# Parallel transformer block: grouped-query ALiBi attention, quantised linear branch, residual input

A Trainium2 kernel in raw Bass, and a series of changes to it. Each change is traced through the code, then its result is given.

The kernel normalises 64 tiles of 128 tokens, makes queries, keys and values, and adds an int8-weight linear branch, a projected attention result and the input. Queries and keys are split into three bfloat16 parts and stored to `parts_dram`; 64 units (batch and key-value head) read them back as row sets, which give each query's maximum, and column sets, which give the exponentials. After a prologue over eleven tiles, each unit runs sixteen slots in which the Tensor, Vector and Scalar engines, with Pool beside them, interleave attention for one unit and, where there is one, preparation of a later tile and projection of an earlier one. All ordering between engines and transfers is by counted semaphores. The row scores alternate between two `ps_row` buffers, while most other matrix results share the single bank `ps_work`.

## The inputs

The reference program's inputs, by name, type and shape:

~~~text
L0_attn_x: float32 [8, 1024, 256]
L0_attn_Wq: float32 [256, 256]
L0_attn_Wk: float32 [128, 256]
L0_attn_Wv: float32 [128, 256]
L0_attn_Wo: float32 [256, 256]
L0_attn_bo: float32 [256]
L0_ffn_weight_q: int8 [256, 256]
L0_ffn_weight_scale: float32 [256]
L0_ffn_bias: float32 [256]
~~~

## The kernel

This version passes the check below.

~~~python
from contextlib import ExitStack
import numpy as np
import concourse.bass as bass
import concourse.mybir as mybir
from concourse.alu_op_type import AluOpType as ALU
F32 = mybir.dt.float32
BF16 = mybir.dt.bfloat16
I8 = mybir.dt.int8
I32 = mybir.dt.int32
ACT = mybir.ActivationFunctionType
AX_X = mybir.AxisListType.X
P = 128
BATCH, SEQ, EMBED = 8, 1024, 256
HEADS, KV_HEADS, HEAD_DIM = 16, 8, 16
GROUP = HEADS // KV_HEADS
TOKENS = BATCH * SEQ
TILES = TOKENS // P
UNITS = BATCH * KV_HEADS
BLOCKS = SEQ // P
HALF = SEQ // 2
EC = EMBED // P
PARTS = 3
QK_CHUNKS = 3
PAIRS = ((3, 0, 0, 0, 1), (2, 1, 0, 0, 1), (1, 2, 0, 0, 0))
SPLIT_ROWS = sum(p[0] for p in PAIRS) * HEAD_DIM
ALIBI_ROWS = 3 * BLOCKS
ROW_K = SPLIT_ROWS + ALIBI_ROWS
MAX_ROWS = 2
COL_K = ROW_K + MAX_ROWS
V_COLS = 32
LN_EPS = 1e-5
Q_EPS = 1e-6
Q_MAX = 127.0
ROUND = 12582912.0
SCALE = HEAD_DIM ** -0.5
PREP_AHEAD = 11
FIRST_TILES = 9
BULK_TILES = 10
OUT_BEHIND = 9
RING = 32
ATT_RING = 16
PBUFS = 4
SLOTS = 2 * BLOCKS
ROW_SET = 3 + 1 + GROUP * 3 + 1
COL_SET = ROW_SET + GROUP * MAX_ROWS
def alibi_rows():
    tok = np.arange(SEQ)
    block, inside = tok // P, tok % P
    onehot = (block[None, :] == np.arange(BLOCKS)[:, None]).astype(np.float64)
    far = np.arange(BLOCKS)[:, None] - block[None, :]
    q = np.stack([2.0 ** -(1 + e) * np.concatenate([onehot, onehot, onehot * inside])
                  for e in range(GROUP)], 1)
    one = np.concatenate([-float(P) * abs(far), np.sign(far) * inside[None, :], -np.sign(far) * 1.0])
    k = np.stack([np.concatenate([4.0 ** -g * one, np.ones((MAX_ROWS, SEQ))])
                  for g in range(KV_HEADS)])
    dist = -abs(np.arange(P)[:, None] - np.arange(P)[None, :]).astype(np.float64)
    d = np.stack([np.concatenate([2.0 ** -(GROUP * g + e + 1) * dist for e in range(GROUP)], 1)
                  for g in range(KV_HEADS)])
    return [a.astype(np.dtype("bfloat16")) for a in (q, k, d)]
def build(nc, x, wqk_t, wv_t, wo_t, w8_t, w_scale, bias_attn, bias_lin, q_alibi, k_alibi, diag,
          eye, parts_dram, out):
    ctx = ExitStack()
    with ctx:
        def sb(name, shape, dt=F32):
            return ctx.enter_context(nc.sbuf_tensor(name, shape, dt))
        def sem(name):
            return ctx.enter_context(nc.semaphore(name))
        wqk = sb("wqk", [P, EC, QK_CHUNKS * P])
        wv = sb("wv", [P, EC, P])
        wo = sb("wo", [P, EC, EMBED])
        w8_words = sb("w8_words", [P, EC, EMBED // 4], I32)
        w8 = sb("w8", [P, EC, EMBED], BF16)
        wscale = sb("wscale", [P, EMBED])
        bias = sb("bias", [P, EMBED])
        bias2 = sb("bias2", [P, EMBED])
        eye_f = sb("eye_f", [P, P])
        eye_b = sb("eye_b", [P, P], BF16)
        half_pow = sb("half_pow", [P, 1])
        base = sb("base", [P, RING, EMBED])
        stats = sb("stats", [P, 2, 6])
        mean_var = sb("mean_var", [P, 2, 2])
        rstd = sb("rstd", [P, 2, 2])
        xn = sb("xn", [P, 2, EMBED])
        amax = sb("amax", [P, 2, 1])
        xscale = sb("xscale", [P, 2, 1])
        xinv = sb("xinv", [P, 2, 1])
        xclip = sb("xclip", [P, EMBED])
        xround = sb("xround", [P, EMBED])
        xq = sb("xq", [P, 2, EMBED], BF16)
        xn_t = sb("xn_t", [P, EC, P])
        xq_t = sb("xq_t", [P, EC, P], BF16)
        rest = sb("rest", [P, 2, QK_CHUNKS * P])
        parts = sb("parts", [P, 2, PARTS, QK_CHUNKS * P], BF16)
        lin = sb("lin", [P, 2, EMBED])
        v_all = sb("v_all", [P, RING, P])
        k_row = sb("k_row", [P, 2, SEQ], BF16)
        q_row = sb("q_row", [P, 2, GROUP, SEQ], BF16)
        d_row = sb("d_row", [P, 2, GROUP * P], BF16)
        k_col = sb("k_col", [P, 2, SEQ], BF16)
        q_col = sb("q_col", [P, 2, GROUP, SEQ], BF16)
        d_col = sb("d_col", [P, 2, GROUP * P], BF16)
        v_unit = sb("v_unit", [P, 2, BLOCKS, V_COLS])
        row_max = sb("row_max", [P, 2, BLOCKS])
        neg_max = sb("neg_max", [P, 2, MAX_ROWS * BLOCKS], BF16)
        neg_max_t = sb("neg_max_t", [MAX_ROWS * BLOCKS, 2, P], BF16)
        probs = sb("probs", [P, PBUFS, GROUP, SEQ])
        pv_out = sb("pv_out", [P, HALF])
        rsum = sb("rsum", [P, 4, 4])
        att = sb("att", [P, ATT_RING, EMBED])
        att_tile = sb("att_tile", [P, 2, EMBED])
        att_t = sb("att_t", [P, 2, EC, P])
        out_tile = sb("out_tile", [P, 2, EMBED])
        ps_row = [ctx.enter_context(nc.psum_tensor(f"ps_row{i}", [P, SEQ], F32)) for i in range(2)]
        ps_col = [ctx.enter_context(nc.psum_tensor(f"ps_col{i}", [P, HALF], F32)) for i in range(2)]
        ps_pv = ctx.enter_context(nc.psum_tensor("ps_pv", [P, HALF], F32))
        ps_work = ctx.enter_context(nc.psum_tensor("ps_work", [P, HALF], F32))
        early = [(ps_row[i][:, 0:HALF], ps_row[i][:, HALF:SEQ]) for i in range(2)]
        work = (ps_work[:, :], ps_work[:, :])
        consts_loaded = sem("consts_loaded")
        alibi_loaded = sem("alibi_loaded")
        consts_made = sem("consts_made")
        w8_ready = sem("w8_ready")
        first_x_loaded = [sem(f"first_x_loaded{i}") for i in range(2)]
        x_loaded = sem("x_loaded")
        stats_ready = sem("stats_ready")
        rstd_ready = sem("rstd_ready")
        xn_ready = sem("xn_ready")
        xscale_ready = sem("xscale_ready")
        xq_ready = sem("xq_ready")
        xn_turned = sem("xn_turned")
        xn_t_ready = sem("xn_t_ready")
        qkv_made = sem("qkv_made")
        v_kept = sem("v_kept")
        high_ready = sem("high_ready")
        rest_ready = sem("rest_ready")
        middle_ready = sem("middle_ready")
        low_ready = sem("low_ready")
        parts_stored = sem("parts_stored")
        xq_turned = sem("xq_turned")
        xq_t_ready = sem("xq_t_ready")
        lin_made = sem("lin_made")
        lin_scaled = sem("lin_scaled")
        base_ready = sem("base_ready")
        row_set_loaded = [sem(f"row_set_loaded{i}") for i in range(2)]
        col_set_loaded = [sem(f"col_set_loaded{i}") for i in range(2)]
        v_unit_ready = sem("v_unit_ready")
        row_scores = sem("row_scores")
        row_max_found = sem("row_max_found")
        max_split = sem("max_split")
        max_turned = sem("max_turned")
        max_t_ready = sem("max_t_ready")
        col_scores = sem("col_scores")
        exp_done = sem("exp_done")
        pv_done = sem("pv_done")
        pv_copied = sem("pv_copied")
        pv_turned = sem("pv_turned")
        rsum_ready = sem("rsum_ready")
        att_normed = sem("att_normed")
        att_tile_ready = sem("att_tile_ready")
        att_turned = sem("att_turned")
        att_t_ready = sem("att_t_ready")
        projected = sem("projected")
        out_ready = sem("out_ready")
        out_stored = [sem(f"out_stored{i}") for i in range(2)]
        CONSTS = 16 * 8
        ALIBI = 16 * 2
        def wait(eng, s, value):
            if isinstance(value, int) and value <= 0:
                return
            eng.wait_ge(s, value)
        def wait_apart(eng, s, value):
            if isinstance(value, int) and value <= 0:
                return
            if not isinstance(value, int):
                eng.wait_ge(consts_loaded, CONSTS)
            eng.wait_ge(s, value)
        SEGMENTS = [
            (0, 1, True, False, False, 2, True),
            (1, OUT_BEHIND, True, True, False, 2, True),
            (OUT_BEHIND, UNITS - PREP_AHEAD, True, True, True, 2, True),
            (UNITS - PREP_AHEAD, UNITS - 3, False, True, True, 2, True),
            (UNITS - 3, UNITS - 2, False, True, True, 2, False),
            (UNITS - 2, UNITS - 1, False, True, True, 1, False),
            (UNITS - 1, UNITS, False, True, True, 0, False),
        ]
        def run_units(eng, unit):
            for first, end, prep, prev, proj, row_heads, row_set in SEGMENTS:
                flags = dict(prep=prep, prev=prev, proj=proj, row_heads=row_heads, row_set=row_set)
                if end - first == 1:
                    unit(first, first % 2, flags)
                else:
                    assert (end - first) % 2 == 0
                    with eng.Fori(first, end - 1, 2) as u0:
                        for j in range(2):
                            unit(u0 + j, (first + j) % 2, flags)
        def staggered(eng, first, end, step):
            step(first, None, first % 2)
            step(first + 1, first, (first + 1) % 2)
            with eng.Fori(first + 2, end - 2, 2) as t0:
                for j in range(2):
                    step(t0 + j, t0 + j - 1, (first + j) % 2)
            step(end - 1, end - 2, (end - 1) % 2)
            step(None, end - 1, end % 2)
        def bank_half(block):
            return block // (BLOCKS // 2), (block % (BLOCKS // 2)) * P
        block = ctx.enter_context(nc.Block())
        @block.sync
        def _(sp):
            def load_x(t):
                sp.dma_start(base[:, bass.ds(t % RING, 1), :].rearrange("p a d -> p (a d)"),
                             x[bass.ds(t * P, P), :]).then_inc(x_loaded, 16)
            def store_parts(t, par):
                wait_apart(sp, parts_stored, 16 * QK_CHUNKS * t)
                wait_apart(sp, low_ready, t + 1)
                for c in range(QK_CHUNKS):
                    sp.dma_start(parts_dram[c * P:(c + 1) * P, :, bass.ds(t * P, P)],
                                 parts[:, par, :, c * P:(c + 1) * P]).then_inc(parts_stored, 16)
            def load_set(u, k_dst, q_dst, d_dst, k_rows, done):
                g, tok = u % KV_HEADS, (u // KV_HEADS) * SEQ
                def rows(dst, feature, pick):
                    at = 0
                    for n, q_part, q_step, k_part, k_step in PAIRS:
                        part, step = (q_part, q_step) if pick == "q" else (k_part, k_step)
                        src = parts_dram[bass.ds(feature, HEAD_DIM), part:part + (n if step else 1),
                                         bass.ds(tok, SEQ)]
                        if not step:
                            src = src.broadcast_to([HEAD_DIM, n, SEQ])
                        sp.dma_start(dst[at:at + n * HEAD_DIM, :], src).then_inc(done, 16)
                        at += n * HEAD_DIM
                rows(k_dst, HEADS * HEAD_DIM + g * HEAD_DIM, "k")
                for e in range(GROUP):
                    rows(q_dst[:, e, :], (g * GROUP + e) * HEAD_DIM, "q")
                sp.dma_start(k_dst[SPLIT_ROWS:k_rows, :],
                             k_alibi[bass.ds(g, 1), 0:k_rows - SPLIT_ROWS, :].rearrange(
                                 "a r s -> (a r) s")).then_inc(done, 16)
                sp.dma_start(d_dst, diag[bass.ds(g, 1), :, :].rearrange(
                    "a p n -> (a p) n")).then_inc(done, 16)
            def load_row_set(u, par):
                load_set(u, k_row[:, par, :], q_row[:, par, :, :], d_row[:, par, :], ROW_K,
                         row_set_loaded[par])
            def load_col_set(u, par):
                load_set(u, k_col[:, par, :], q_col[:, par, :, :], d_col[:, par, :], COL_K,
                         col_set_loaded[par])
            def place_max(u, par, e):
                wait_apart(sp, max_t_ready, GROUP * u + e + 1)
                for m in range(MAX_ROWS):
                    sp.dma_start(q_col[ROW_K + m:ROW_K + m + 1, par, e, :].rearrange(
                        "p (a r) -> p a r", a=BLOCKS),
                        neg_max_t[m * BLOCKS:(m + 1) * BLOCKS, e, :]).then_inc(
                            col_set_loaded[par], 16)
            sp.dma_start(base[:, 0, :], x[0:P, :]).then_inc(first_x_loaded[0], 16)
            sp.dma_start(eye_f[:, :], eye).then_inc(consts_loaded, 16)
            sp.dma_start(base[:, 1:BULK_TILES, :],
                         x[P:BULK_TILES * P, :].rearrange("(t p) d -> p t d", p=P)).then_inc(
                             first_x_loaded[1], 16)
            for dst, src in ((wqk, wqk_t), (wv, wv_t), (w8_words, w8_t), (wo, wo_t)):
                sp.dma_start(dst[:, :, :], src.rearrange("(c p) n -> p c n", p=P)).then_inc(
                    consts_loaded, 16)
            for dst, src in ((wscale, w_scale), (bias, bias_attn), (bias2, bias_lin)):
                sp.dma_start(dst[:, :], src.unsqueeze(0).broadcast_to([P, EMBED])).then_inc(
                    consts_loaded, 16)
            load_x(BULK_TILES)
            for dst in (q_row, q_col):
                sp.dma_start(dst[SPLIT_ROWS:ROW_K, :, :, :].rearrange("r s e n -> r s (e n)"),
                             q_alibi.rearrange("r e n -> r (e n)").unsqueeze(1).broadcast_to(
                                 [ALIBI_ROWS, 2, GROUP * SEQ])).then_inc(alibi_loaded, 16)
            def next_x(t):
                wait_apart(sp, x_loaded, 16 * (t - BULK_TILES))
                load_x(t)
            store_parts(0, 0)
            with sp.Fori(1, BLOCKS - 2, 2) as t0:
                for j in range(2):
                    store_parts(t0 + j, (1 + j) % 2)
            store_parts(BLOCKS - 1, (BLOCKS - 1) % 2)
            sp.wait_ge(parts_stored, 16 * QK_CHUNKS * BLOCKS)
            load_row_set(0, 0)
            store_parts(8, 0)
            load_row_set(1, 1)
            load_col_set(0, 0)
            store_parts(9, 1)
            place_max(0, 0, 0)
            store_parts(10, 0)
            place_max(0, 0, 1)
            sp.wait_ge(row_scores, GROUP * BLOCKS)
            load_row_set(2, 0)
            def unit(u, par, f):
                if f["prep"]:
                    if f["proj"]:
                        wait_apart(sp, out_ready, u - OUT_BEHIND)
                    next_x(u + PREP_AHEAD)
                not_last = not (isinstance(u, int) and u == UNITS - 1)
                if not_last:
                    wait_apart(sp, col_scores, 2 * SLOTS * u)
                    load_col_set(u + 1, 1 - par)
                    place_max(u + 1, 1 - par, 0)
                if f["proj"]:
                    store_out(u - OUT_BEHIND, (par + OUT_BEHIND) % 2)
                if not_last:
                    place_max(u + 1, 1 - par, 1)
                if f["row_set"]:
                    wait_apart(sp, row_scores, BLOCKS * GROUP * (u + 2))
                    wait_apart(sp, parts_stored,
                               16 * QK_CHUNKS * (u + PREP_AHEAD if f["prep"] else TILES))
                    load_row_set(u + 3, 1 - par)
                if f["prep"]:
                    store_parts(u + PREP_AHEAD, (par + PREP_AHEAD) % 2)
            def store_out(t, par):
                wait_apart(sp, out_ready, t + 1)
                sp.dma_start(out[bass.ds(t * P, P), :], out_tile[:, par, :]).then_inc(
                    out_stored[par], 16)
            run_units(sp, unit)
            first = TILES - OUT_BEHIND
            with sp.Fori(first, TILES - 2, 2) as t0:
                for j in range(2):
                    store_out(t0 + j, (first + j) % 2)
            store_out(TILES - 1, (TILES - 1) % 2)
            for s in out_stored:
                wait_apart(sp, s, 16 * TILES // 2)
        @block.gpsimd
        def _(pool):
            pool.memset(half_pow[:, :], -0.5).then_inc(consts_made, 1)
            pool.memset(v_unit[:, :, :, HEAD_DIM + 1:V_COLS], 0.0).then_inc(consts_made, 1)
            pool.memset(v_unit[:, :, :, HEAD_DIM:HEAD_DIM + 1], 1.0).then_inc(consts_made, 1)
            pool.wait_ge(consts_loaded, CONSTS)
            pool.wait_ge(consts_made, 3)
            pool.tensor_tensor(bias[:, :], bias[:, :], bias2[:, :], ALU.add).then_inc(consts_made, 1)
            pool.wait_ge(consts_made, 4)
            def find_rstd(t, par):
                wait_apart(pool, stats_ready, 2 * (t + 1))
                wait_apart(pool, xn_ready, t - 1)
                pool.tensor_scalar(rstd[:, par, 0:1], mean_var[:, par, 1:2], LN_EPS, 1.0, ALU.add,
                                   ALU.mult).then_inc(rstd_ready, 1)
                wait_apart(pool, rstd_ready, 2 * t + 1)
                pool.tensor_tensor(rstd[:, par, 1:2], rstd[:, par, 0:1], half_pow[:, :],
                                   ALU.pow).then_inc(rstd_ready, 1)
            def find_low(t, par):
                wait_apart(pool, middle_ready, t + 1)
                pool.tensor_tensor(parts[:, par, 2, :], rest[:, par, :], parts[:, par, 1, :],
                                   ALU.subtract).then_inc(low_ready, 1)
            def add_linear(t, par):
                here = base[:, bass.ds(t % RING, 1), :].rearrange("p a d -> p (a d)")
                wait_apart(pool, lin_scaled, t + 1)
                pool.tensor_tensor(here, here, bias[:, :], ALU.add).then_inc(base_ready, 1)
                wait_apart(pool, base_ready, 2 * t + 1)
                pool.tensor_tensor(here, here, lin[:, par, :], ALU.add).then_inc(base_ready, 1)
            def gather_v(u, par):
                wait_apart(pool, pv_done, BLOCKS * (u - 1))
                src = v_all[:, bass.ds((u // KV_HEADS) % (RING // BLOCKS) * BLOCKS, BLOCKS),
                            bass.ds(u % KV_HEADS * HEAD_DIM, HEAD_DIM)]
                pool.tensor_copy(v_unit[:, par, :, 0:HEAD_DIM], src).then_inc(v_unit_ready, 1)
            def take_att(t, par):
                pool.tensor_copy(att_tile[:, par, :], att[:, bass.ds(t % ATT_RING, 1), :].rearrange(
                    "p a d -> p (a d)")).then_inc(att_tile_ready, 1)
            find_rstd(0, 0)
            find_rstd(1, 1)
            def first_step(new, old, par):
                if new is not None and not (isinstance(new, int) and new + 1 < 2):
                    find_rstd(new + 1, 1 - par)
                if old is not None:
                    find_low(old, 1 - par)
                    add_linear(old, 1 - par)
            staggered(pool, 0, FIRST_TILES, first_step)
            for t in range(FIRST_TILES, PREP_AHEAD):
                if t > FIRST_TILES:
                    find_rstd(t, t % 2)
                find_low(t, t % 2)
                add_linear(t, t % 2)
            gather_v(0, 0)
            def unit(u, par, f):
                t, tpar = u + PREP_AHEAD, (par + PREP_AHEAD) % 2
                if f["proj"]:
                    wait_apart(pool, att_normed, GROUP * (u - 1))
                    wait_apart(pool, att_turned, u - OUT_BEHIND)
                    take_att(u - OUT_BEHIND, (par + OUT_BEHIND) % 2)
                if not (isinstance(u, int) and u == UNITS - 1):
                    wait_apart(pool, v_kept, u + PREP_AHEAD if f["prep"] else TILES)
                    gather_v(u + 1, 1 - par)
                if f["prep"]:
                    find_rstd(t, tpar)
                    find_low(t, tpar)
                    add_linear(t, tpar)
            run_units(pool, unit)
            def last_step(new, old, par):
                if new is not None:
                    wait_apart(pool, att_normed, GROUP * UNITS)
                    wait_apart(pool, att_turned, new - 1)
                    take_att(new, par)
            staggered(pool, TILES - OUT_BEHIND, TILES, last_step)
        @block.vector
        def _(dve):
            def x_at(t):
                return base[:, bass.ds(t % RING, 1), :].rearrange("p a d -> p (a d)")
            def find_stats(t, par):
                wait(dve, rstd_ready, 2 * (t - 1))
                dve.bn_stats(stats[:, par, :], x_at(t)).then_inc(stats_ready, 1)
                wait_apart(dve, stats_ready, 2 * t + 1)
                dve.bn_aggr(mean_var[:, par, :], stats[:, par, :]).then_inc(stats_ready, 1)
            def normalise(t, par):
                dve.wait_ge(stats_ready, 2 * t + 2)
                dve.wait_ge(rstd_ready, 2 * (t + 1))
                wait(dve, xq_ready, 3 * (t - 1))
                wait(dve, xn_turned, t - 1)
                dve.tensor_scalar(xn[:, par, :], x_at(t), mean_var[:, par, 0:1], rstd[:, par, 1:2],
                                  ALU.subtract, ALU.mult).then_inc(xn_ready, 1)
            def find_scale(t, par):
                dve.wait_ge(xn_ready, t + 1)
                wait(dve, lin_scaled, t - 1)
                dve.tensor_reduce(amax[:, par, :], xn[:, par, :], AX_X, ALU.max,
                                  apply_absolute_value=True).then_inc(xscale_ready, 1)
                dve.wait_ge(xscale_ready, 3 * t + 1)
                dve.tensor_scalar(xscale[:, par, :], amax[:, par, :], Q_EPS, 1.0 / Q_MAX, ALU.max,
                                  ALU.mult).then_inc(xscale_ready, 1)
                dve.wait_ge(xscale_ready, 3 * t + 2)
                dve.reciprocal(xinv[:, par, :], xscale[:, par, :]).then_inc(xscale_ready, 1)
            def quantise(t, par):
                dve.wait_ge(xscale_ready, 3 * (t + 1))
                wait(dve, xq_ready, 3 * t)
                dve.tensor_scalar(xclip[:, :], xn[:, par, :], xinv[:, par, :], Q_MAX, ALU.mult,
                                  ALU.min).then_inc(xq_ready, 1)
                dve.wait_ge(xq_ready, 3 * t + 1)
                dve.tensor_scalar(xround[:, :], xclip[:, :], -Q_MAX - 1, ROUND, ALU.max,
                                  ALU.add).then_inc(xq_ready, 1)
                dve.wait_ge(xq_ready, 3 * t + 2)
                wait(dve, xq_turned, t - 1)
                dve.tensor_scalar(xq[:, par, :], xround[:, :], -ROUND, None,
                                  ALU.add).then_inc(xq_ready, 1)
            def find_rest(t, par, bank):
                dve.wait_ge(high_ready, t + 1)
                wait(dve, low_ready, t - 1)
                dve.tensor_tensor(rest[:, par, :], bank[:, 0:QK_CHUNKS * P], parts[:, par, 0, :],
                                  ALU.subtract).then_inc(rest_ready, 1)
                dve.wait_ge(rest_ready, t + 1)
                dve.tensor_copy(parts[:, par, 1, :], rest[:, par, :]).then_inc(middle_ready, 1)
            def scale_lin(t, par, bank):
                dve.wait_ge(lin_made, t + 1)
                wait(dve, base_ready, 2 * (t - 1))
                dve.scalar_tensor_tensor(out=lin[:, par, :], in0=bank[:, 0:EMBED],
                                         scalar=xscale[:, par, :], in1=wscale[:, :], op0=ALU.mult,
                                         op1=ALU.mult).then_inc(lin_scaled, 1)
            dve.wait_ge(first_x_loaded[0], 16)
            find_stats(0, 0)
            dve.wait_ge(first_x_loaded[1], 16)
            find_stats(1, 1)
            dve.wait_ge(consts_loaded, CONSTS)
            dve.tensor_copy(eye_b[:, :], eye_f[:, :]).then_inc(w8_ready, 1)
            dve.tensor_copy(w8[:, :, :], w8_words[:, :, :].bitcast(I8)).then_inc(w8_ready, 1)
            def first_step(new, old, par):
                if new is not None:
                    normalise(new, par)
                    if not (isinstance(new, int) and new == 0):
                        find_stats(new + 1, 1 - par)
                if old is not None:
                    find_rest(old, 1 - par, early[1 - par][1])
                if new is not None:
                    find_scale(new, par)
                    quantise(new, par)
                if old is not None:
                    scale_lin(old, 1 - par, early[1 - par][0])
            staggered(dve, 0, FIRST_TILES, first_step)
            def reduce_block(n, e, qb):
                dve.wait_ge(row_scores, BLOCKS * n + qb + 1)
                if qb == 0:
                    wait(dve, max_split, 2 * (n - 1))
                dve.tensor_reduce(row_max[:, e, qb:qb + 1], ps_row[qb % 2][:, :], AX_X,
                                  ALU.max).then_inc(row_max_found, 1)
            def split_max(n, e):
                dve.wait_ge(row_max_found, BLOCKS * (n + 1))
                wait(dve, max_turned, n - 1)
                dve.tensor_scalar(neg_max[:, e, 0:BLOCKS], row_max[:, e, :], -1.0, None,
                                  ALU.mult).then_inc(max_split, 1)
                dve.wait_ge(max_split, 2 * n + 1)
                dve.scalar_tensor_tensor(out=neg_max[:, e, BLOCKS:2 * BLOCKS], in0=row_max[:, e, :],
                                         scalar=-1.0, in1=neg_max[:, e, 0:BLOCKS], op0=ALU.mult,
                                         op1=ALU.subtract).then_inc(max_split, 1)
            for n in range(3):
                t = FIRST_TILES + n
                for qb in range(BLOCKS):
                    reduce_block(n, n % 2, qb)
                    if t < PREP_AHEAD:
                        if qb == 0 and n > 0:
                            dve.wait_ge(x_loaded, 16 * (t - BULK_TILES + 1))
                            find_stats(t, t % 2)
                        if qb == 1:
                            normalise(t, t % 2)
                            find_scale(t, t % 2)
                            quantise(t, t % 2)
                        if qb == 5:
                            find_rest(t, t % 2, work[1])
                split_max(n, n % 2)
                if t < PREP_AHEAD:
                    scale_lin(t, t % 2, work[0])
            def norm(u):
                dve.wait_ge(pv_turned, u + 1)
                wait(dve, att_normed, GROUP * u)
                turned = ps_work[:, :].rearrange("p (s e h c) -> p e h s c", s=4, e=GROUP, h=2)
                dve.reciprocal(rsum[:, :, :],
                               ps_work[:, :].rearrange("p (s j c) -> p s j c", s=4, j=4)[
                                   :, :, :, HEAD_DIM:HEAD_DIM + 1].rearrange(
                                       "p s j c -> p s (j c)")).then_inc(rsum_ready, 1)
                dve.wait_ge(rsum_ready, u + 1)
                for e in range(GROUP):
                    dst = att[:, bass.ds(u // KV_HEADS % 2 * BLOCKS, BLOCKS),
                              bass.ds(u % KV_HEADS * GROUP * HEAD_DIM + e * HEAD_DIM, HEAD_DIM)]
                    sums = rsum[:, :, 2 * e:2 * e + 2].rearrange("p s h -> p h s").unsqueeze(3)
                    dve.tensor_tensor(dst.rearrange("p (h s) c -> p h s c", h=2),
                                      turned[:, e, :, :, 0:HEAD_DIM],
                                      sums.broadcast_to([P, 2, 4, HEAD_DIM]),
                                      ALU.mult).then_inc(att_normed, 1)
            def finish(t, par, bank):
                dve.wait_ge(projected, t + 1)
                dve.wait_ge(base_ready, 2 * (t + 1))
                stored = (t - par) // 2
                wait(dve, out_stored[par], 16 * stored)
                dve.tensor_tensor(out_tile[:, par, :], bank[:, 0:EMBED], x_at(t),
                                  ALU.add).then_inc(out_ready, 1)
            def unit(u, par, f):
                t, tpar = u + PREP_AHEAD, (par + PREP_AHEAD) % 2
                for s in range(SLOTS):
                    if s < BLOCKS and f["row_heads"] >= 1:
                        reduce_block(GROUP * u + 3, 1, s)
                    if s >= BLOCKS and f["row_heads"] >= 2:
                        reduce_block(GROUP * u + 4, 0, s - BLOCKS)
                    if s == 2 and f["prep"]:
                        wait(dve, x_loaded, 16 * (t - BULK_TILES + 1))
                        find_stats(t, tpar)
                    if s == 3 and f["prev"]:
                        norm(u - 1)
                    if s == 4 and f["prep"]:
                        normalise(t, tpar)
                    if s == 5 and f["prep"]:
                        find_scale(t, tpar)
                    if s == 6 and f["prep"]:
                        quantise(t, tpar)
                    if s == 7 and f["row_heads"] >= 1:
                        split_max(GROUP * u + 3, 1)
                    if s == 7 and f["proj"]:
                        finish(u - OUT_BEHIND, (par + OUT_BEHIND) % 2, work[1])
                    if s == 11 and f["prep"]:
                        find_rest(t, tpar, work[1])
                    if s == 15 and f["row_heads"] >= 2:
                        split_max(GROUP * u + 4, 0)
                    if s == 15 and f["prep"]:
                        scale_lin(t, tpar, work[0])
            run_units(dve, unit)
            norm(UNITS - 1)
            def last_step(new, old, par):
                if old is not None:
                    finish(old, 1 - par, early[1 - par][1])
            staggered(dve, TILES - OUT_BEHIND, TILES, last_step)
        @block.scalar
        def _(act):
            def keep_xn_t(t, bank):
                act.wait_ge(xn_turned, t + 1)
                wait(act, qkv_made, t)
                act.activation(xn_t[:, :, :].rearrange("p c n -> p (c n)"), bank[:, 0:EMBED],
                               ACT.Copy).then_inc(xn_t_ready, 1)
            def keep_qkv(t, par, bank):
                act.wait_ge(qkv_made, t + 1)
                act.activation(v_all[:, bass.ds(t % RING, 1), :].rearrange("p a d -> p (a d)"),
                               bank[:, QK_CHUNKS * P:], ACT.Copy).then_inc(v_kept, 1)
                wait(act, parts_stored, 16 * QK_CHUNKS * (t - 1))
                act.activation(parts[:, par, 0, :], bank[:, 0:QK_CHUNKS * P],
                               ACT.Copy).then_inc(high_ready, 1)
            def keep_xq_t(t, bank):
                act.wait_ge(xq_turned, t + 1)
                wait(act, lin_made, t)
                act.activation(xq_t[:, :, :].rearrange("p c n -> p (c n)"),
                               bank.bitcast(BF16)[:, 0:EMBED], ACT.Copy).then_inc(xq_t_ready, 1)
            def first_step(new, old, par):
                if new is not None:
                    keep_xn_t(new, early[par][0])
                if old is not None:
                    keep_xq_t(old, early[1 - par][0])
                if new is not None:
                    keep_qkv(new, par, early[par][1])
            staggered(act, 0, FIRST_TILES, first_step)
            def keep_max_t(u, par, e):
                act.wait_ge(max_turned, GROUP * u + e + 1)
                if not (isinstance(u, int) and u == 0):
                    act.wait_ge(col_set_loaded[1 - par],
                                16 * COL_SET * ((u - 1 - (1 - par)) // 2 + 1))
                act.activation(neg_max_t[:, e, :], work[0].bitcast(BF16)[
                    0:MAX_ROWS * BLOCKS, 0:P], ACT.Copy).then_inc(max_t_ready, 1)
            for n in range(2):
                t = FIRST_TILES + n
                keep_xn_t(t, work[0])
                keep_qkv(t, t % 2, work[1])
                keep_xq_t(t, work[0])
                keep_max_t(0, 0, n)
            def exps(u, s):
                c, e = s // GROUP, s % GROUP
                if e == 0:
                    wait(act, pv_done, BLOCKS * u + c - PBUFS + 1)
                for h in range(2):
                    act.wait_ge(col_scores, 2 * SLOTS * u + 2 * s + h + 1)
                    act.activation(probs[:, c % PBUFS, e, h * HALF:(h + 1) * HALF], ps_col[h][:, :],
                                   ACT.Exp, scale=SCALE).then_inc(exp_done, 1)
            def keep_pv(u):
                act.wait_ge(pv_done, BLOCKS * (u + 1))
                wait(act, pv_turned, u)
                act.activation(pv_out[:, :], ps_pv[:, :], ACT.Copy).then_inc(pv_copied, 1)
            def keep_att_t(t, par, bank):
                act.wait_ge(att_turned, t + 1)
                act.activation(att_t[:, par, :, :].rearrange("p c n -> p (c n)"), bank[:, 0:EMBED],
                               ACT.Copy).then_inc(att_t_ready, 1)
            def unit(u, par, f):
                t, tpar = u + PREP_AHEAD, (par + PREP_AHEAD) % 2
                for s in range(SLOTS):
                    if s == 2 and f["prev"]:
                        keep_pv(u - 1)
                    exps(u, s)
                    if s == 0 and not (isinstance(u, int) and u == UNITS - 1):
                        keep_max_t(u + 1, 1 - par, 0)
                    if s == 4 and f["proj"]:
                        wait(act, projected, u - OUT_BEHIND)
                        keep_att_t(u - OUT_BEHIND, (par + OUT_BEHIND) % 2, work[0])
                    if s == 8 and f["prep"]:
                        keep_xn_t(t, work[0])
                    if s == 9 and f["row_heads"] >= 1:
                        keep_max_t(u + 1, 1 - par, 1)
                    if s == 10 and f["prep"]:
                        keep_qkv(t, tpar, work[1])
                    if s == 12 and f["prep"]:
                        keep_xq_t(t, work[0])
            run_units(act, unit)
            keep_pv(UNITS - 1)
            def last_step(new, old, par):
                if new is not None:
                    wait(act, projected, new - 1)
                    keep_att_t(new, par, early[par][0])
            staggered(act, TILES - OUT_BEHIND, TILES, last_step)
        @block.tensor
        def _(pe):
            def turn_xn(t, par, bank):
                pe.wait_ge(xn_ready, t + 1)
                for c in range(EC):
                    mm = pe.transpose(bank[:, c * P:(c + 1) * P], xn[:, par, c * P:(c + 1) * P],
                                      eye_f[:, :])
                mm.then_inc(xn_turned, 1)
            def make_qkv(t, bank):
                pe.wait_ge(xn_t_ready, t + 1)
                for m in range(QK_CHUNKS):
                    for c in range(EC):
                        pe.matmul(bank[:, m * P:(m + 1) * P], wqk[:, c, m * P:(m + 1) * P],
                                  xn_t[:, c, :], start=(c == 0), stop=(c == EC - 1))
                for c in range(EC):
                    mm = pe.matmul(bank[:, QK_CHUNKS * P:], xn_t[:, c, :], wv[:, c, :],
                                   start=(c == 0), stop=(c == EC - 1))
                mm.then_inc(qkv_made, 1)
            def turn_xq(t, par, bank):
                pe.wait_ge(xq_ready, 3 * (t + 1))
                for c in range(EC):
                    mm = pe.transpose(bank.bitcast(BF16)[:, c * P:(c + 1) * P],
                                      xq[:, par, c * P:(c + 1) * P], eye_b[:, :])
                mm.then_inc(xq_turned, 1)
            def make_lin(t, bank):
                pe.wait_ge(xq_t_ready, t + 1)
                for c in range(EC):
                    mm = pe.matmul(bank[:, 0:EMBED], xq_t[:, c, :], w8[:, c, :], start=(c == 0),
                                   stop=(c == EC - 1))
                mm.then_inc(lin_made, 1)
            def free_after_max(n):
                wait(pe, max_t_ready, n)
            pe.wait_ge(consts_loaded, CONSTS)
            pe.wait_ge(w8_ready, 2)
            def first_step(new, old, par):
                if new is not None:
                    wait(pe, lin_scaled, new - 1)
                    turn_xn(new, par, early[par][0])
                if old is not None:
                    turn_xq(old, 1 - par, early[1 - par][0])
                if new is not None:
                    wait(pe, rest_ready, new - 1)
                    make_qkv(new, early[par][1])
                if old is not None:
                    make_lin(old, early[1 - par][0])
            staggered(pe, 0, FIRST_TILES, first_step)
            def row_block(n, par, e, qb):
                wait(pe, row_max_found, BLOCKS * n + qb - 1)
                diag_half, diag_at = bank_half(qb)
                q = q_row[0:ROW_K, par, e, qb * P:(qb + 1) * P]
                for h in range(2):
                    here = ps_row[qb % 2][:, h * HALF:(h + 1) * HALF]
                    mm = pe.matmul(here, q, k_row[0:ROW_K, par, h * HALF:(h + 1) * HALF], start=True,
                                   stop=(h != diag_half))
                    if h == diag_half:
                        mm = pe.matmul(here[:, diag_at:diag_at + P], eye_b[:, :],
                                       d_row[:, par, e * P:(e + 1) * P], start=False, stop=True)
                mm.then_inc(row_scores, 1)
            def turn_max(n, e):
                pe.wait_ge(max_split, 2 * (n + 1))
                pe.transpose(work[0].bitcast(BF16)[0:MAX_ROWS * BLOCKS, 0:P], neg_max[:, e, :],
                             eye_b[:, :]).then_inc(max_turned, 1)
            def wait_row_set(u, par):
                pe.wait_ge(row_set_loaded[par], 16 * ROW_SET * ((u - par) // 2 + 1))
            pe.wait_ge(lin_scaled, FIRST_TILES)
            pe.wait_ge(rest_ready, FIRST_TILES)
            pe.wait_ge(alibi_loaded, ALIBI)
            wait_row_set(0, 0)
            for n in range(3):
                t = FIRST_TILES + n
                if n == 2:
                    wait_row_set(1, 1)
                for qb in range(BLOCKS):
                    row_block(n, n // 2, n % 2, qb)
                    if qb == 0 and n > 0:
                        pe.wait_ge(lin_scaled, t)
                        turn_max(n - 1, (n - 1) % 2)
                    if t < PREP_AHEAD:
                        if qb == 3:
                            free_after_max(n)
                            turn_xn(t, t % 2, work[0])
                        if qb == 4:
                            make_qkv(t, work[1])
                        if qb == 6:
                            pe.wait_ge(rest_ready, t + 1)
                            turn_xq(t, t % 2, work[0])
                        if qb == 7:
                            make_lin(t, work[0])
            def col_block(u, par, s):
                c, e = s // GROUP, s % GROUP
                diag_half, diag_at = bank_half(c)
                k = k_col[0:COL_K, par, c * P:(c + 1) * P]
                for h in range(2):
                    wait(pe, exp_done, 2 * SLOTS * u + 2 * s + h - 1)
                    mm = pe.matmul(ps_col[h][:, :], k, q_col[0:COL_K, par, e, h * HALF:(h + 1) * HALF],
                                   start=True, stop=(h != diag_half))
                    if h == diag_half:
                        mm = pe.matmul(ps_col[h][:, diag_at:diag_at + P], eye_b[:, :],
                                       d_col[:, par, e * P:(e + 1) * P], start=False, stop=True)
                    mm.then_inc(col_scores, 1)
            def pv_block(u, par, c):
                pe.wait_ge(exp_done, 2 * SLOTS * u + 2 * GROUP * (c + 1))
                if c == 0:
                    wait(pe, pv_copied, u)
                    pe.wait_ge(v_unit_ready, u + 1)
                for j in range(4):
                    mm = pe.matmul(ps_pv[32 * j:32 * j + 32, :], v_unit[:, par, c, :],
                                   probs[:, c % PBUFS, j // 2, (j % 2) * HALF:(j % 2 + 1) * HALF],
                                   start=(c == 0), stop=(c == BLOCKS - 1))
                mm.then_inc(pv_done, 1)
            def turn_pv(u):
                pe.wait_ge(pv_copied, u + 1)
                for s in range(4):
                    mm = pe.transpose(ps_work[:, s * P:(s + 1) * P], pv_out[:, s * P:(s + 1) * P],
                                      eye_f[:, :])
                mm.then_inc(pv_turned, 1)
            def turn_att(t, par, bank):
                pe.wait_ge(att_tile_ready, t + 1)
                for c in range(EC):
                    mm = pe.transpose(bank[:, c * P:(c + 1) * P], att_tile[:, par, c * P:(c + 1) * P],
                                      eye_f[:, :])
                mm.then_inc(att_turned, 1)
            def project(t, par, bank):
                pe.wait_ge(att_t_ready, t + 1)
                for c in range(EC):
                    mm = pe.matmul(bank[:, 0:EMBED], att_t[:, par, c, :], wo[:, c, :],
                                   start=(c == 0), stop=(c == EC - 1))
                mm.then_inc(projected, 1)
            def unit(u, par, f):
                t, tpar = u + PREP_AHEAD, (par + PREP_AHEAD) % 2
                before = u - OUT_BEHIND, (par + OUT_BEHIND) % 2
                for s in range(SLOTS):
                    if s == 0:
                        pe.wait_ge(col_set_loaded[par], 16 * COL_SET * ((u - par) // 2 + 1))
                    col_block(u, par, s)
                    if s < BLOCKS and f["row_heads"] >= 1:
                        row_block(GROUP * u + 3, 1 - par, 1, s)
                    if s >= BLOCKS and f["row_heads"] >= 2:
                        if s == BLOCKS:
                            wait_row_set(u + 2, par)
                        row_block(GROUP * u + 4, par, 0, s - BLOCKS)
                    if s == 1 and f["prev"]:
                        pv_block(u - 1, 1 - par, BLOCKS - 1)
                    if s >= 3 and s % 2:
                        pv_block(u, par, (s - 3) // 2)
                    if s == 0 and not (isinstance(u, int) and u == UNITS - 1):
                        pe.wait_ge(lin_scaled, u + PREP_AHEAD if f["prep"] else TILES)
                        free_after_max(GROUP * u + 2)
                        turn_max(GROUP * u + 2, 0)
                    if s == 2 and f["prev"]:
                        free_after_max(GROUP * u + 3 if not (isinstance(u, int) and u == UNITS - 1)
                                       else GROUP * u + 2)
                        turn_pv(u - 1)
                    if s == 4 and f["proj"]:
                        pe.wait_ge(att_normed, GROUP * u)
                        turn_att(*before, work[0])
                    if s == 6 and f["proj"]:
                        project(*before, work[1])
                    if s == 8 and f["prep"]:
                        if f["proj"]:
                            pe.wait_ge(out_ready, u - OUT_BEHIND + 1)
                        elif f["prev"]:
                            pe.wait_ge(att_normed, GROUP * u)
                        else:
                            free_after_max(GROUP * u + 3)
                        turn_xn(t, tpar, work[0])
                    if s == 9 and f["row_heads"] >= 1:
                        if f["prep"]:
                            pe.wait_ge(xn_t_ready, t + 1)
                        else:
                            pe.wait_ge(out_ready, u - OUT_BEHIND + 1)
                        turn_max(GROUP * u + 3, 1)
                    if s == 10 and f["prep"]:
                        free_after_max(GROUP * u + 4)
                        make_qkv(t, work[1])
                    if s == 12 and f["prep"]:
                        pe.wait_ge(rest_ready, t + 1)
                        turn_xq(t, tpar, work[0])
                    if s == 14 and f["prep"]:
                        make_lin(t, work[0])
            run_units(pe, unit)
            pv_block(UNITS - 1, (UNITS - 1) % 2, BLOCKS - 1)
            pe.wait_ge(out_ready, UNITS - OUT_BEHIND)
            turn_pv(UNITS - 1)
            def last_step(new, old, par):
                if new is not None:
                    turn_att(new, par, early[par][0])
                if old is not None:
                    wait(pe, out_ready, old - 1)
                    project(old, 1 - par, early[1 - par][1])
            staggered(pe, TILES - OUT_BEHIND, TILES, last_step)
def kernel(**inputs):
    import concourse.bacc as bacc
    from concourse.bass_utils import run_bass_kernel_spmd
    def arr(name):
        return np.asarray(inputs[name])
    q_al, k_al, dg = alibi_rows()
    arrays = {
        "x": np.ascontiguousarray(arr("L0_attn_x").reshape(TOKENS, EMBED)),
        "wqk_t": np.ascontiguousarray(
            np.concatenate([arr("L0_attn_Wq"), arr("L0_attn_Wk")], 0).T),
        "wv_t": np.ascontiguousarray(arr("L0_attn_Wv").T),
        "wo_t": np.ascontiguousarray(arr("L0_attn_Wo").T),
        "w8_t": np.ascontiguousarray(arr("L0_ffn_weight_q").T).view(np.int32),
        "w_scale": arr("L0_ffn_weight_scale"),
        "bias_attn": arr("L0_attn_bo"),
        "bias_lin": arr("L0_ffn_bias"),
        "q_alibi": q_al,
        "k_alibi": k_al,
        "diag": dg,
        "eye": np.eye(P, dtype=np.float32),
    }
    nc = bacc.Bacc("TRN2", target_bir_lowering=False, num_devices=1)
    aps = [nc.dram_tensor(n, a.shape, mybir.dt.from_np(a.dtype), kind="ExternalInput").ap()
           for n, a in arrays.items()]
    parts_dram = nc.dram_tensor("parts_dram", (QK_CHUNKS * P, PARTS, TOKENS), BF16).ap()
    out = nc.dram_tensor("out", (TOKENS, EMBED), F32, kind="ExternalOutput").ap()
    build(nc, *aps, parts_dram, out)
    r = run_bass_kernel_spmd(nc, [arrays], core_ids=[0])
    return r.results[0]["out"].reshape(BATCH, SEQ, EMBED)
~~~

## The check

Each version is built for the chip and then run in the instruction-level simulator with its race detector on. The run must end, and the outputs must be finite and agree with the reference within bounds. A version can fail by a data race (a PSUM bank conflict among them), a semaphore race, a deadlock, NaN or inf, wrong values, a read of memory that it has not written, or a refusal by the build. The simulator fills memory that was never written with NaN and refuses most reads of bytes that still belong to an earlier tile.

## Change 1, to the kernel above

~~~diff
--- before.py
+++ after.py
@@ -612,7 +612,6 @@
                     if s == 0 and not (isinstance(u, int) and u == UNITS - 1):
                         keep_max_t(u + 1, 1 - par, 0)
                     if s == 4 and f["proj"]:
-                        wait(act, projected, u - OUT_BEHIND)
                         keep_att_t(u - OUT_BEHIND, (par + OUT_BEHIND) % 2, work[0])
                     if s == 8 and f["prep"]:
                         keep_xn_t(t, work[0])
@@ -626,7 +625,6 @@
             keep_pv(UNITS - 1)
             def last_step(new, old, par):
                 if new is not None:
-                    wait(act, projected, new - 1)
                     keep_att_t(new, par, early[par][0])
             staggered(act, TILES - OUT_BEHIND, TILES, last_step)
         @block.tensor
~~~

The change removes the Scalar engine's two waits on `projected` before `keep_att_t`, one in the steady `unit` and one in the closing `last_step`. Two things are to be checked: whether every `project` that reads `att_t[:, par]` in `unit` has finished before `keep_att_t` overwrites that slot, and whether `att_turned` alone establishes the same order in the `last_step` sequence of `turn_att` and `project`.

`att_t` has two slots, so `keep_att_t(t)` overwrites what `project(t - 2)` read. In `unit`, with t = u − 9, the Tensor queue issues `turn_att` at slot 4 and `project` at slot 6. `project(t - 2)` and `project(t - 1)` therefore stand in units u − 2 and u − 1, ahead of `turn_att(t)`. The Trainium skill's page "TensorE: Matmul & The Clock Gate" states that a transpose is a matmul in transpose mode and that matmuls complete in program order. Each `turn_att` adds one to `att_turned` on its last transpose, so `act.wait_ge(att_turned, t + 1)` passes only after both projections have ended.

In `last_step`, tiles 55 to 63 run with `turn_att(new)` before `project(old)`, where old = new − 1. For tile 57 the Tensor order is `turn_att(56)`, `project(55)`, `turn_att(57)`, so `att_turned` at 58 follows the last read of that slot. Tiles 55 and 56 replace the inputs of projections 53 and 54, issued in units 62 and 63. The same count orders every overwrite.

Verdict: it passes the check.

Result: the version passed the check.

## Change 2, to the kernel above

~~~diff
--- before.py
+++ after.py
@@ -516,6 +516,14 @@
             def unit(u, par, f):
                 t, tpar = u + PREP_AHEAD, (par + PREP_AHEAD) % 2
                 for s in range(SLOTS):
+                    if s == 3 and f["prev"]:
+                        norm(u - 1)
+                    if s == 7 and f["proj"]:
+                        finish(u - OUT_BEHIND, (par + OUT_BEHIND) % 2, work[1])
+                    if s == 11 and f["prep"]:
+                        find_rest(t, tpar, work[1])
+                    if s == 15 and f["prep"]:
+                        scale_lin(t, tpar, work[0])
                     if s < BLOCKS and f["row_heads"] >= 1:
                         reduce_block(GROUP * u + 3, 1, s)
                     if s >= BLOCKS and f["row_heads"] >= 2:
@@ -523,8 +531,6 @@
                     if s == 2 and f["prep"]:
                         wait(dve, x_loaded, 16 * (t - BULK_TILES + 1))
                         find_stats(t, tpar)
-                    if s == 3 and f["prev"]:
-                        norm(u - 1)
                     if s == 4 and f["prep"]:
                         normalise(t, tpar)
                     if s == 5 and f["prep"]:
@@ -533,14 +539,8 @@
                         quantise(t, tpar)
                     if s == 7 and f["row_heads"] >= 1:
                         split_max(GROUP * u + 3, 1)
-                    if s == 7 and f["proj"]:
-                        finish(u - OUT_BEHIND, (par + OUT_BEHIND) % 2, work[1])
-                    if s == 11 and f["prep"]:
-                        find_rest(t, tpar, work[1])
                     if s == 15 and f["row_heads"] >= 2:
                         split_max(GROUP * u + 4, 0)
-                    if s == 15 and f["prep"]:
-                        scale_lin(t, tpar, work[0])
             run_units(dve, unit)
             norm(UNITS - 1)
             def last_step(new, old, par):
@@ -609,7 +609,7 @@
                     if s == 2 and f["prev"]:
                         keep_pv(u - 1)
                     exps(u, s)
-                    if s == 0 and not (isinstance(u, int) and u == UNITS - 1):
+                    if s == 1 and not (isinstance(u, int) and u == UNITS - 1):
                         keep_max_t(u + 1, 1 - par, 0)
                     if s == 4 and f["proj"]:
                         wait(act, projected, u - OUT_BEHIND)
@@ -757,24 +757,29 @@
                     mm = pe.matmul(bank[:, 0:EMBED], att_t[:, par, c, :], wo[:, c, :],
                                    start=(c == 0), stop=(c == EC - 1))
                 mm.then_inc(projected, 1)
+            def ahead_row_block(u, par, f, i):
+                if i < BLOCKS and f["row_heads"] >= 1:
+                    row_block(GROUP * u + 3, 1 - par, 1, i)
+                if i >= BLOCKS and f["row_heads"] >= 2:
+                    row_block(GROUP * u + 4, par, 0, i - BLOCKS)
             def unit(u, par, f):
                 t, tpar = u + PREP_AHEAD, (par + PREP_AHEAD) % 2
                 before = u - OUT_BEHIND, (par + OUT_BEHIND) % 2
                 for s in range(SLOTS):
                     if s == 0:
                         pe.wait_ge(col_set_loaded[par], 16 * COL_SET * ((u - par) // 2 + 1))
+                    if s == BLOCKS and f["row_heads"] >= 2:
+                        wait_row_set(u + 2, par)
+                    if s % 2 == 0:
+                        ahead_row_block(u, par, f, s)
                     col_block(u, par, s)
-                    if s < BLOCKS and f["row_heads"] >= 1:
-                        row_block(GROUP * u + 3, 1 - par, 1, s)
-                    if s >= BLOCKS and f["row_heads"] >= 2:
-                        if s == BLOCKS:
-                            wait_row_set(u + 2, par)
-                        row_block(GROUP * u + 4, par, 0, s - BLOCKS)
+                    if s % 2 == 0:
+                        ahead_row_block(u, par, f, s + 1)
                     if s == 1 and f["prev"]:
                         pv_block(u - 1, 1 - par, BLOCKS - 1)
                     if s >= 3 and s % 2:
                         pv_block(u, par, (s - 3) // 2)
-                    if s == 0 and not (isinstance(u, int) and u == UNITS - 1):
+                    if s == 1 and not (isinstance(u, int) and u == UNITS - 1):
                         pe.wait_ge(lin_scaled, u + PREP_AHEAD if f["prep"] else TILES)
                         free_after_max(GROUP * u + 2)
                         turn_max(GROUP * u + 2, 0)
~~~

The change issues the Tensor engine's row blocks in pairs around each even `col_block`, moves four Vector steps ahead of `reduce_block`, and shifts the first `turn_max` and `keep_max_t` to slot 1. Two things are to be checked: whether each `row_max_found` wait in `row_block` is met without later Tensor work, and whether `ps_work` has one user at a time around `turn_max` and `turn_pv`.

Over all row blocks, number b = 8n + qb waits for `row_max_found` to reach b − 1, so block i of a unit's sixteen needs reduction i − 2. Vector steps fed by the Tensor engine stand before four reductions: `norm` before 3 needs `turn_pv` of slot 2, `finish` before 7 needs `project` of slot 6, `find_rest` before 11 needs `make_qkv` of slot 10, and `scale_lin` before 15 needs `make_lin` of slot 14. The blocks needing these reductions are 5, 9, 13 and the next unit's block 1, issued in slots 4, 8, 12 and the next slot 0. Every feeder is issued earlier.

At slot 1 `turn_max` waits for `max_t_ready` 2u + 2 and for `lin_scaled` u + 11 (64 without preparation), so the bank's earlier readers have finished. `keep_max_t` runs after `exps(u, 1)`, whose column block precedes `turn_max`, and raises `max_t_ready` to 2u + 3. At slot 2 `turn_pv` waits for exactly that count. In unit 63 no `turn_max` runs and 2u + 2 = 128 covers the previous one. The bank has one user at a time.

Verdict: it passes the check.

Result: the version passed the check.

## Change 3, to the kernel above

~~~diff
--- before.py
+++ after.py
@@ -444,6 +444,7 @@
             dve.wait_ge(consts_loaded, CONSTS)
             dve.tensor_copy(eye_b[:, :], eye_f[:, :]).then_inc(w8_ready, 1)
             dve.tensor_copy(w8[:, :, :], w8_words[:, :, :].bitcast(I8)).then_inc(w8_ready, 1)
+            dve.wait_ge(x_loaded, 2 * 16)
             def first_step(new, old, par):
                 if new is not None:
                     normalise(new, par)
~~~

The change makes the Vector engine wait for `x_loaded` to reach 32 before its first `normalise`. Two things are to be checked: whether the sync queue issues two `load_x` transfers without first needing a result of the Vector engine's `first_step`, and whether every tile that `find_stats` reads in `first_step` is covered by `first_x_loaded` or `x_loaded`.

Ahead of `store_parts(0, 0)`, the sync queue has one transfer that raises `x_loaded`: `load_x(BULK_TILES)`, for tile 10, which gives 16. The next one is `next_x(u + PREP_AHEAD)` in `unit` 0, for tile 11. Ahead of it in the same program stands `store_parts(0, 0)`, which waits for `low_ready` 1. `find_low(0)` on Pool gives that count after `middle_ready` 1, and `middle_ready` comes from `find_rest(0)` inside the Vector engine's `first_step`.

The tiles read in `first_step` do not need the wait. `find_stats(new + 1)` covers tiles 2 to 9, and `first_x_loaded[1]` covers tiles 1 to 9.

The circle closes: Vector holds at `x_loaded` 32 with 16 present, the sync queue holds at `low_ready` 1, and Pool cannot supply it. Pool stops even before `find_low(0)`, in `find_rstd(2)`, which wants `stats_ready` 6 while tiles 0 and 1 gave 4. The Tensor engine waits for `xn_ready` 1 from `normalise(0)`, and Scalar waits for `xn_turned` 1 behind it. Nothing can move.

Verdict: it deadlocks.

Result: the version deadlocked.

~~~text
DeadlockException: Deadlock detected!
simulate(): machine quiescent with 43 timeline(s) still parked — deadlock:
  core 0 I-1563: parked on SemWait { wait: SyncWait { sync_type: semaphore, id: 107, ant_name: Some("stats_ready"), wait_mode: sem_ge_imm, wait_value: Some(6), wait_reg: None }, receive_overhead_ns: 8 }
  core 0 I-2155: parked on SemWait { wait: SyncWait { sync_type: semaphore, id: 106, ant_name: Some("x_loaded"), wait_mode: sem_ge_imm, wait_value: Some(32), wait_reg: None }, receive_overhead_ns: 11 }
  core 0 I-3887: parked on SemWait { wait: SyncWait { sync_type: semaphore, id: 112, ant_name: Some("xn_turned"), wait_mode: sem_ge_imm, wait_value: Some(1), wait_reg: None }, receive_overhead_ns: 8 }
[cut]
~~~

## Change 4, on top of change 2

~~~diff
--- before.py
+++ after.py
@@ -516,31 +516,33 @@
             def unit(u, par, f):
                 t, tpar = u + PREP_AHEAD, (par + PREP_AHEAD) % 2
                 for s in range(SLOTS):
+                    if s % 2 == 0:
+                        for qb in (s % BLOCKS, s % BLOCKS + 1):
+                            if s < BLOCKS and f["row_heads"] >= 1:
+                                reduce_block(GROUP * u + 3, 1, qb)
+                            if s >= BLOCKS and f["row_heads"] >= 2:
+                                reduce_block(GROUP * u + 4, 0, qb)
                     if s == 3 and f["prev"]:
                         norm(u - 1)
+                    if s == 3 and f["prep"]:
+                        wait(dve, x_loaded, 16 * (t - BULK_TILES + 1))
+                        find_stats(t, tpar)
+                    if s == 5 and f["prep"]:
+                        normalise(t, tpar)
+                    if s == 6 and f["row_heads"] >= 1:
+                        split_max(GROUP * u + 3, 1)
                     if s == 7 and f["proj"]:
                         finish(u - OUT_BEHIND, (par + OUT_BEHIND) % 2, work[1])
+                    if s == 7 and f["prep"]:
+                        find_scale(t, tpar)
+                    if s == 9 and f["prep"]:
+                        quantise(t, tpar)
                     if s == 11 and f["prep"]:
                         find_rest(t, tpar, work[1])
+                    if s == 14 and f["row_heads"] >= 2:
+                        split_max(GROUP * u + 4, 0)
                     if s == 15 and f["prep"]:
                         scale_lin(t, tpar, work[0])
-                    if s < BLOCKS and f["row_heads"] >= 1:
-                        reduce_block(GROUP * u + 3, 1, s)
-                    if s >= BLOCKS and f["row_heads"] >= 2:
-                        reduce_block(GROUP * u + 4, 0, s - BLOCKS)
-                    if s == 2 and f["prep"]:
-                        wait(dve, x_loaded, 16 * (t - BULK_TILES + 1))
-                        find_stats(t, tpar)
-                    if s == 4 and f["prep"]:
-                        normalise(t, tpar)
-                    if s == 5 and f["prep"]:
-                        find_scale(t, tpar)
-                    if s == 6 and f["prep"]:
-                        quantise(t, tpar)
-                    if s == 7 and f["row_heads"] >= 1:
-                        split_max(GROUP * u + 3, 1)
-                    if s == 15 and f["row_heads"] >= 2:
-                        split_max(GROUP * u + 4, 0)
             run_units(dve, unit)
             norm(UNITS - 1)
             def last_step(new, old, par):
@@ -768,13 +770,13 @@
                 for s in range(SLOTS):
                     if s == 0:
                         pe.wait_ge(col_set_loaded[par], 16 * COL_SET * ((u - par) // 2 + 1))
-                    if s == BLOCKS and f["row_heads"] >= 2:
-                        wait_row_set(u + 2, par)
-                    if s % 2 == 0:
-                        ahead_row_block(u, par, f, s)
                     col_block(u, par, s)
-                    if s % 2 == 0:
-                        ahead_row_block(u, par, f, s + 1)
+                    if s < BLOCKS and f["row_heads"] >= 1:
+                        row_block(GROUP * u + 3, 1 - par, 1, s)
+                    if s >= BLOCKS and f["row_heads"] >= 2:
+                        if s == BLOCKS:
+                            wait_row_set(u + 2, par)
+                        row_block(GROUP * u + 4, par, 0, s - BLOCKS)
                     if s == 1 and f["prev"]:
                         pv_block(u - 1, 1 - par, BLOCKS - 1)
                     if s >= 3 and s % 2:
~~~

The change makes the Vector engine reduce row blocks in pairs at even slots, moves its preparation and `split_max` steps, and returns the Tensor engine to one `row_block` per slot after `col_block`. Two things are to be checked: whether the second `reduce_block` of each pair waits only on Tensor work that can proceed without later Vector steps, and whether `quantise` at slot 9 precedes every need for `xq_ready`.

At even slot s the second `reduce_block` waits for row block s + 1, issued at Tensor slot s + 1; that block needs reduction s − 1, finished in the preceding pair. Tensor steps issued before it also wait on Vector results. `turn_att` (slot 4) needs `norm`, placed before pair 4/5. `turn_xn` (slot 8) needs `normalise` and `finish`, before pair 8/9. `turn_max` (slot 9) needs `split_max`, done at Vector slot 6, and `turn_xq` (slot 12) needs `find_rest`, before pair 12/13. Conversely, `norm`, `finish`, `find_rest` and `scale_lin` need Tensor slots 2, 6, 10 and 14, which wait on nothing behind those steps.

`xq_ready` gains three per tile. `turn_xq(t, tpar, work[0])` at Tensor slot 12 needs 3(t + 1). `find_scale` at Vector slot 7 completes `xscale_ready`, and `quantise` at slot 9 supplies the three increments before pair 12/13, whose second block stands behind `turn_xq`. `normalise(t)` at slot 5 asks only for 3(t − 1), supplied by earlier units or the prologue. Both consumers outside `quantise` find their counts.

Verdict: it passes the check.

Result: the version passed the check.

## Change 5, on top of change 1

~~~diff
--- before.py
+++ after.py
@@ -35,7 +35,7 @@
 SCALE = HEAD_DIM ** -0.5
 PREP_AHEAD = 11
 FIRST_TILES = 9
-BULK_TILES = 10
+BULK_TILES = 8
 OUT_BEHIND = 9
 RING = 32
 ATT_RING = 16
@@ -195,11 +195,9 @@
                             unit(u0 + j, (first + j) % 2, flags)
         def staggered(eng, first, end, step):
             step(first, None, first % 2)
-            step(first + 1, first, (first + 1) % 2)
-            with eng.Fori(first + 2, end - 2, 2) as t0:
+            with eng.Fori(first + 1, end - 1, 2) as t0:
                 for j in range(2):
-                    step(t0 + j, t0 + j - 1, (first + j) % 2)
-            step(end - 1, end - 2, (end - 1) % 2)
+                    step(t0 + j, t0 + j - 1, (first + 1 + j) % 2)
             step(None, end - 1, end % 2)
         def bank_half(block):
             return block // (BLOCKS // 2), (block % (BLOCKS // 2)) * P
@@ -268,15 +266,17 @@
                 wait_apart(sp, x_loaded, 16 * (t - BULK_TILES))
                 load_x(t)
             store_parts(0, 0)
-            with sp.Fori(1, BLOCKS - 2, 2) as t0:
+            with sp.Fori(1, BULK_TILES - 2, 2) as t0:
                 for j in range(2):
                     store_parts(t0 + j, (1 + j) % 2)
-            store_parts(BLOCKS - 1, (BLOCKS - 1) % 2)
-            sp.wait_ge(parts_stored, 16 * QK_CHUNKS * BLOCKS)
+            store_parts(BULK_TILES - 1, (BULK_TILES - 1) % 2)
+            sp.wait_ge(parts_stored, 16 * QK_CHUNKS * BULK_TILES)
             load_row_set(0, 0)
+            next_x(9)
             store_parts(8, 0)
             load_row_set(1, 1)
             load_col_set(0, 0)
+            next_x(10)
             store_parts(9, 1)
             place_max(0, 0, 0)
             store_parts(10, 0)
@@ -349,6 +349,7 @@
                             bass.ds(u % KV_HEADS * HEAD_DIM, HEAD_DIM)]
                 pool.tensor_copy(v_unit[:, par, :, 0:HEAD_DIM], src).then_inc(v_unit_ready, 1)
             def take_att(t, par):
+                wait_apart(pool, att_turned, t - 1)
                 pool.tensor_copy(att_tile[:, par, :], att[:, bass.ds(t % ATT_RING, 1), :].rearrange(
                     "p a d -> p (a d)")).then_inc(att_tile_ready, 1)
             find_rstd(0, 0)
@@ -370,7 +371,6 @@
                 t, tpar = u + PREP_AHEAD, (par + PREP_AHEAD) % 2
                 if f["proj"]:
                     wait_apart(pool, att_normed, GROUP * (u - 1))
-                    wait_apart(pool, att_turned, u - OUT_BEHIND)
                     take_att(u - OUT_BEHIND, (par + OUT_BEHIND) % 2)
                 if not (isinstance(u, int) and u == UNITS - 1):
                     wait_apart(pool, v_kept, u + PREP_AHEAD if f["prep"] else TILES)
@@ -383,7 +383,6 @@
             def last_step(new, old, par):
                 if new is not None:
                     wait_apart(pool, att_normed, GROUP * UNITS)
-                    wait_apart(pool, att_turned, new - 1)
                     take_att(new, par)
             staggered(pool, TILES - OUT_BEHIND, TILES, last_step)
         @block.vector
@@ -391,6 +390,12 @@
             def x_at(t):
                 return base[:, bass.ds(t % RING, 1), :].rearrange("p a d -> p (a d)")
             def find_stats(t, par):
+                if isinstance(t, int) and t < BULK_TILES:
+                    dve.wait_ge(first_x_loaded[min(t, 1)], 16)
+                elif t is not None and not isinstance(t, int) or t >= BULK_TILES:
+                    wait(dve, x_loaded, 16 * (t - BULK_TILES + 1))
+                stats_of(t, par)
+            def stats_of(t, par):
                 wait(dve, rstd_ready, 2 * (t - 1))
                 dve.bn_stats(stats[:, par, :], x_at(t)).then_inc(stats_ready, 1)
                 wait_apart(dve, stats_ready, 2 * t + 1)
@@ -437,18 +442,18 @@
                 dve.scalar_tensor_tensor(out=lin[:, par, :], in0=bank[:, 0:EMBED],
                                          scalar=xscale[:, par, :], in1=wscale[:, :], op0=ALU.mult,
                                          op1=ALU.mult).then_inc(lin_scaled, 1)
-            dve.wait_ge(first_x_loaded[0], 16)
             find_stats(0, 0)
             dve.wait_ge(first_x_loaded[1], 16)
-            find_stats(1, 1)
+            stats_of(1, 1)
             dve.wait_ge(consts_loaded, CONSTS)
             dve.tensor_copy(eye_b[:, :], eye_f[:, :]).then_inc(w8_ready, 1)
             dve.tensor_copy(w8[:, :, :], w8_words[:, :, :].bitcast(I8)).then_inc(w8_ready, 1)
+            dve.wait_ge(x_loaded, 2 * 16)
             def first_step(new, old, par):
                 if new is not None:
                     normalise(new, par)
                     if not (isinstance(new, int) and new == 0):
-                        find_stats(new + 1, 1 - par)
+                        stats_of(new + 1, 1 - par)
                 if old is not None:
                     find_rest(old, 1 - par, early[1 - par][1])
                 if new is not None:
@@ -478,7 +483,6 @@
                     reduce_block(n, n % 2, qb)
                     if t < PREP_AHEAD:
                         if qb == 0 and n > 0:
-                            dve.wait_ge(x_loaded, 16 * (t - BULK_TILES + 1))
                             find_stats(t, t % 2)
                         if qb == 1:
                             normalise(t, t % 2)
@@ -522,7 +526,7 @@
                         reduce_block(GROUP * u + 4, 0, s - BLOCKS)
                     if s == 2 and f["prep"]:
                         wait(dve, x_loaded, 16 * (t - BULK_TILES + 1))
-                        find_stats(t, tpar)
+                        stats_of(t, tpar)
                     if s == 3 and f["prev"]:
                         norm(u - 1)
                     if s == 4 and f["prep"]:
@@ -601,6 +605,7 @@
                 act.activation(pv_out[:, :], ps_pv[:, :], ACT.Copy).then_inc(pv_copied, 1)
             def keep_att_t(t, par, bank):
                 act.wait_ge(att_turned, t + 1)
+                wait(act, projected, t - 1)
                 act.activation(att_t[:, par, :, :].rearrange("p c n -> p (c n)"), bank[:, 0:EMBED],
                                ACT.Copy).then_inc(att_t_ready, 1)
             def unit(u, par, f):
~~~

The change cuts `BULK_TILES` to eight, loads tiles 9 and 10 through `next_x`, reshapes the `staggered` loop, and moves several waits into helpers. Two things are to be checked: whether `staggered` gives every step its former tile and parity, and whether `x_loaded` can reach 32 before the Vector engine's `first_step` without the sync queue needing `low_ready` or `parts_stored` from that step.

For `staggered(eng, 0, 9, step)` the loop `Fori(first + 1, end - 1, 2)` starts at 1, 3, 5 and 7 and covers tiles 1 to 8, with parities 1 and 0. From 55 to 64 it starts at 56 to 62 and covers 56 to 63, with parities 0 and 1. Each step has its former tile and parity.

With `BULK_TILES = 8`, `load_x(BULK_TILES)` brings tile 8 and raises `x_loaded` to 16. The second increment comes from `next_x(9)`, placed after `store_parts` for tiles 0 to 7, a wait for `parts_stored` 384, and `load_row_set(0, 0)`. `store_parts(0, 0)` first waits for `low_ready` 1.

That count needs Pool's `find_low(0)`, which needs `middle_ready` 1 from `find_rest(0)` in the Vector engine's `first_step`. Vector stands before it at `dve.wait_ge(x_loaded, 2 * 16)` with 16 present. Pool is already held in its loop: `find_rstd(2)` wants `stats_ready` 6, and tiles 0 and 1 gave 4. Tensor waits for `xn_ready` 1 and Scalar for `xn_turned` 1. The circle is closed.

Verdict: it deadlocks.

Result: the version deadlocked.

~~~text
DeadlockException: Deadlock detected!
simulate(): machine quiescent with 43 timeline(s) still parked — deadlock:
  core 0 I-1578: parked on SemWait { wait: SyncWait { sync_type: semaphore, id: 107, ant_name: Some("stats_ready"), wait_mode: sem_ge_reg, wait_value: None, wait_reg: Some("Pool_tmp_1574") }, receive_overhead_ns: 8 }
  core 0 I-2135: parked on SemWait { wait: SyncWait { sync_type: semaphore, id: 106, ant_name: Some("x_loaded"), wait_mode: sem_ge_imm, wait_value: Some(32), wait_reg: None }, receive_overhead_ns: 11 }
  core 0 I-3807: parked on SemWait { wait: SyncWait { sync_type: semaphore, id: 112, ant_name: Some("xn_turned"), wait_mode: sem_ge_imm, wait_value: Some(1), wait_reg: None }, receive_overhead_ns: 8 }
[cut]
~~~
